# A change to a kernel

A Trainium2 kernel in raw Bass. Each change is traced through the code before it is run; then its result is given, and at the end why.

## The inputs

From the reference program:

~~~python
kernel_name = 'mk_perceiver_d2_seqx_r2_6d8007'
~~~

The reference program's inputs, by name, type and shape:

~~~text
x: float32 [32, 32, 512]
ctx_1024: float32 [32, 257, 512]
L0_xattn_Wq: float32 [512, 512]
L0_xattn_bq: float32 [512]
L0_xattn_Wk: float32 [512, 512]
L0_xattn_bk: float32 [512]
L0_xattn_Wv: float32 [512, 512]
L0_xattn_bv: float32 [512]
L0_attn_ln_gamma: float32 [512]
L0_attn_ln_beta: float32 [512]
L0_attn_w_qkv: float32 [3072, 512]
L0_attn_w_out: float32 [512, 1024]
L0_attn_b_out: float32 [512]
L0_ffn_gate_w: float32 [16, 512]
L0_ffn_gate_bias: float32 [16]
L0_ffn_w1: float32 [16, 256, 512]
L0_ffn_w2: float32 [16, 512, 256]
L0_ffn_w3: float32 [16, 256, 512]
L0_ffn_ws1: float32 [256, 512]
L0_ffn_ws2: float32 [512, 256]
L0_ffn_ws3: float32 [256, 512]
L1_xattn_W_Q: float32 [512, 512]
L1_xattn_b_Q: float32 [512]
L1_xattn_W_K: float32 [512, 512]
L1_xattn_b_K: float32 [512]
L1_xattn_W_V: float32 [512, 512]
L1_xattn_b_V: float32 [512]
L1_xattn_W_O: float32 [512, 512]
L1_xattn_b_O: float32 [512]
L1_attn_wq: float32 [512, 64]
L1_attn_wk: float32 [512, 64]
L1_attn_wv: float32 [512, 64]
L1_attn_fcq_w: float32 [64, 1024]
L1_attn_fcq_b: float32 [1024]
L1_attn_fck_w: float32 [64, 1024]
L1_attn_fck_b: float32 [1024]
L1_attn_fcv_w: float32 [64, 1024]
L1_attn_fcv_b: float32 [1024]
L1_attn_fco_w: float32 [1024, 512]
L1_attn_fco_b: float32 [512]
L1_ffn_w12: float32 [8, 2048, 512]
L1_ffn_w3: float32 [8, 512, 1024]
L1_ffn_gate_w: float32 [8, 512]
~~~

## The kernel

This version passes the check below. Parts that the changes do not touch are left out, as marked.

~~~python
from contextlib import ExitStack
import numpy as np
import concourse.bass as bass
from concourse import mybir
F32 = mybir.dt.float32
F32R = mybir.dt.float32r
U32 = mybir.dt.uint32
ALU = mybir.AluOpType
ACT = mybir.ActivationFunctionType
AX_X = mybir.AxisListType.X
P = 128
B, NQ, D = 32, 32, 512
S = 257
SE = 258
T = B * NQ
NT = T // P
SEQ = P // NQ
DC = D // P
# ... lines 19 to 21 left out
HH = 8
# ... lines 23 to 28 left out
LEAD = 2
# ... lines 30 to 32 left out
F_SIZE, R_SIZE = 74 * 256, 69 * 256
# ... lines 34 to 37 left out
        self.engine, self.sem, self.done, self.turn, self.k, self.per = engine, sem, 0, 0, 0, 0
# ... lines 39 to 61 left out
def build(nc, d, out):
    with ExitStack() as ctx:
        def sb(name, shape, dt=F32):
            return ctx.enter_context(nc.sbuf_tensor(name, shape, dt))
        layer_sems = []
        def sem(name):
            layer_sems.append(nc.alloc_semaphore(name=name))
            return layer_sems[-1]
# ... lines 70 to 82 left out
        ident = sb("ident", [P, P])
# ... lines 84 to 87 left out
        banks = ctx.enter_context(nc.psum_tensor("banks", [P, 8, 512], F32))
        ones, earlier = sb("ones", [P, P], F32R), sb("earlier", [P, P], F32R)
        def mm3(psum, lh, ll, rh, rl, first=True, last=True):
            pe.matmul(psum, lh, rh, start=first, stop=False)
            pe.matmul(psum, lh, rl, start=False, stop=False)
            return pe.matmul(psum, ll, rh, start=False, stop=last)
# ... lines 94 to 100 left out
        def layer_norm(tag, affine=None, ahead=None, keep=None):
# ... lines 102 to 122 left out
            with nc.Block() as block:
# ... lines 124 to 134 left out
                def _(eng):
# ... lines 136 to 144 left out
                    if affine:
                        links.link(dve.tensor_tensor(var2, moments[:, :, 1], rstd[:], ALU.mult))
                        dve.tensor_tensor(var2, var2, rstd[:], ALU.mult).then_inc(s_mom, 1)
                        eng.wait_ge(s_root, 2)
                        links.link(dve.reciprocal(rstd2, root))
                        links.link(dve.tensor_tensor(rstd[:], rstd[:], rstd2, ALU.mult))
                        eng.wait_ge(affine[2], 32)
                    else:
                        dve.scalar_tensor_tensor(offset, moments[:, :, 0], -1.0, rstd[:], ALU.mult, ALU.mult).then_inc(s_off, 1)
                    def normalise(n):
                        wait_free(eng, n)
                        mean, r = moments[:, n, 0:1], rstd[:, n:n + 1]
                        if affine:
                            links.link(dve.scalar_tensor_tensor(xn[n % LX], x[:, n, :], mean, gain, ALU.subtract, ALU.mult))
                            ins = dve.scalar_tensor_tensor(xn[n % LX], xn[n % LX], r, shift, ALU.mult, ALU.add)
                        else:
                            ins = dve.tensor_scalar(xn[n % LX], x[:, n, :], mean, r, ALU.subtract, ALU.mult)
# ... lines 162 to 173 left out
                def _(eng):
# ... lines 175 to 189 left out
                    for n in range(NT):
                        eng.wait_ge(s_turned, n + 1)
                        act.activation(xh[:, :, n * P:(n + 1) * P], chunks(banks[:, n % L, :]), ACT.Copy).then_inc(s_hi, 1)
# ... lines 193 to 200 left out
                def _(eng):
                    for n in range(NT):
# ... lines 203 to 205 left out
                        for c in range(DC):
                            ins = pe.transpose(banks[:, n % L, c * P:(c + 1) * P], xn[n % LX][:, c * P:(c + 1) * P], ident[:])
                        ins.then_inc(s_turned, 1)
        def split_programs(tag, weights, staging):
# ... lines 210 to 213 left out
            def load(eng, which=range(len(weights))):
                for k in which:
# ... lines 216 to 218 left out
            def high(eng, which=range(len(weights))):
                for k in which:
                    eng.wait_ge(s_ld[k], 16)
                    act.activation(weights[k][0], staging[k % slots], ACT.Copy).then_inc(s_hi[k], 1)
            def low(eng, which=range(len(weights))):
                for k in which:
# ... lines 225 to 231 left out
        def gain_loads(eng=None):
            if eng is None:
# ... lines 234 to 238 left out
        def cross_one_head():
# ... lines 240 to 245 left out
            ct = [[f.take(DC, S) for _ in range(SEQ)], None]
            cl = [f.take(D) for _ in range(2)]
            f3 = f.at
            cn = [[Area(fa, F_SIZE, f2 + 2 * D * j).take(2, D) for j in range(SEQ)], None]
            u_row, away = f.take(D), f.take(D)
            n_area = Area(na, N_SIZE)
# ... lines 252 to 258 stand in the diff
                sem(f"xa_{n}") for n in ("x_loaded", "ident_made", "biases", "wq_loaded", "wk_loaded", "wv_loaded"))
            s_qh, s_kh, s_vh, s_ql, s_kl, s_vl = (
                sem(f"xa_{n}") for n in ("wq_high", "wk_high", "wv_high", "wq_low", "wk_low", "wv_low"))
            s_parts, s_bb, s_ur, s_urk, s_bbm, s_tk = (
                sem(f"xa_{n}") for n in ("bias_parts", "bias_product", "u_row", "u_row_kept", "bias_sum", "through_k"))
            s_fold, s_mh, s_ml, s_links0, s_links1 = (
                sem(f"xa_{n}") for n in ("folded", "m_high", "m_low", "links0", "links1"))
            s_mom, s_root, s_xn, s_turned, s_hi, s_lo, s_mm, s_out = (
                sem(f"xa_{n}") for n in ("moments", "root", "normed", "turned", "high", "low", "product", "taken"))
# ... lines 268 to 278 stand in the diff
            wv, r_values = (r.take(DC, D), r.take(DC, D)), r.at
            m = r.take(DC, D), r.take(DC, D)
            with nc.sbuf_tensor("ra_fold", [P, R_FOLD], F32R) as ra2:
                r = Area(ra2, R_FOLD)
                wq, wk = (r.take(DC, D), r.take(DC, D)), (r.take(DC, D), r.take(DC, D))
                bq_parts, bk_wide = r.take(DC, 2), (r.take(DC, P), r.take(DC, P))
                with nc.Block() as block:
                    @block.sync
                    def _(eng):
                        eng.dma_start(staging[0], columns(d["L0_xattn_WqT"])).then_inc(s_wq, 16)
                        eng.dma_start(staging[1], columns(d["L0_xattn_WkT"])).then_inc(s_wk, 16)
# ... lines 290 to 298 stand in the diff
                    def _(eng):
                        pool.memset(ident[:], 0.0).then_inc(s_id, 1)
                        pool.memset(epst[:], LN_EPS)
                        pool.memset(plain, 1.0).then_inc(s_id, 1)
                        eng.wait_ge(s_id, 2)
                        pool.affine_select(out=ident[:], in_=ident[:], compare_op=ALU.not_equal, fill=1.0,
# ... lines 305 to 311 left out
                    def _(eng):
# ... lines 313 to 316 left out
                        act.activation(wq[0], staging[0], ACT.Copy).then_inc(s_qh, 1)
                        eng.wait_ge(s_wk, 16)
                        act.activation(wk[0], staging[1], ACT.Copy).then_inc(s_kh, 1)
                        eng.wait_ge(s_ur, 1)
                        act.activation(u_row, banks[:, 0, :], ACT.Copy).then_inc(s_urk, 1)
                        for c in range(DC):
# ... lines 323 to 326 left out
                            act.activation(m[0][:, c, :], banks[:, MB + c, :], ACT.Copy).then_inc(s_mh, 1)
                        for n in range(NT):
                            eng.wait_ge(s_turned, n + 1)
                            act.activation(xh[:, :, n * P:(n + 1) * P], chunks(banks[:, n % L, :]), ACT.Copy).then_inc(s_hi, 1)
                        eng.wait_ge(s_wv, 16)
                        act.activation(wv[0], staging[2], ACT.Copy).then_inc(s_vh, 1)
                    @block.vector
                    def _(eng):
# ... lines 335 to 345 left out
                        dve.tensor_tensor(product, bq, bk, ALU.mult).then_inc(s_parts, 1)
                        eng.wait_ge(s_qh, 1)
                        dve.tensor_tensor(wq[1], staging[0], wq[0].bitcast(F32), ALU.subtract).then_inc(s_ql, 1)
                        eng.wait_ge(s_kh, 1)
                        dve.tensor_tensor(wk[1], staging[1], wk[0].bitcast(F32), ALU.subtract).then_inc(s_kl, 1)
# ... lines 351 to 358 left out
                        def normalise(n):
                            if n >= L:
                                eng.wait_ge(s_turned, n - L + 1)
                            dve.tensor_scalar(xn[n % L], x[:, n, :], moments[:, n, 0:1], rstd[:, n:n + 1], ALU.subtract,
                                              ALU.mult).then_inc(s_xn, 1)
# ... lines 364 to 379 left out
                    def _(eng):
                        eng.wait_ge(s_ql, 1)
# ... lines 382 to 388 left out
                        eng.wait_ge(s_kl, 1)
# ... lines 390 to 395 left out
                        def turn(n):
# ... lines 397 to 399 left out
                            for c in range(DC):
                                ins = pe.transpose(banks[:, n % L, c * P:(c + 1) * P], xn[n % L][:, c * P:(c + 1) * P], ident[:])
# ... lines 402 to 417 left out
            with nc.sbuf_tensor("fa_cross", [P, F_CROSS], F32) as fa2:
                f = Area(fa2, F_CROSS)
                ct[1] = [f.take(DC, S) for _ in range(SEQ)]
                cn[1] = [f.take(2, D) for _ in range(SEQ)]
                with nc.Block() as block:
# ... lines 423 to 429 stand in the diff
                        eng.wait_ge(s_tk, 1)
                        links.link(dve.reduce_sum(through_k, banks[:, MB + 3, 0:2 * DC].rearrange("p (c k) -> p c k", k=2), AX_X))
                        for j, (h, c) in enumerate(jobs):
                            eng.wait_ge(s_mm, j + 1)
# ... lines 434 to 437 left out
                            links.link(dve.scalar_tensor_tensor(away, x[:, j, :], moments[:, j, 0:1], u_row, ALU.subtract,
                                                                ALU.mult))
                            links.link(dve.reduce_sum(shift[:, j:j + 1], away, AX_X))
                        links.link(dve.tensor_tensor(shift, shift, rstd[:], ALU.mult))
# ... lines 442 to 459 left out
                pr = [f.take(S) for _ in range(2)]
                pt = [f.take(3, P) for _ in range(2)]
                own, last = f.take(SEQ), [f.take(SEQ) for _ in range(2)]
# ... lines 463 to 468 stand in the diff
                with nc.Block() as block:
                    @block.sync
                    def _(eng):
                        gain_loads(eng)
                        with eng.Fori(0, NT // 2 - 1) as i:
# ... lines 474 to 482 stand in the diff
                        eng.wait_ge(s_own, 1)
                        pool.affine_select(out=own, in_=own, compare_op=ALU.is_ge, fill=0.0, base=0,
                                           pattern=[[-NQ, SEQ]], channel_multiplier=1).then_inc(s_own, 1)
                        eng.wait_ge(s_own, 2)
                        pool.affine_select(out=own, in_=own, compare_op=ALU.is_gt, fill=0.0, base=NQ,
                                           pattern=[[NQ, SEQ]], channel_multiplier=-1).then_inc(s_own, 1)
                    @block.scalar
                    def _(eng):
                        def q_tile(n, u):
                            eng.wait_ge(s_sc, SEQ * n + SEQ)
                            act.activation(qg[u], qp[:, :, bass.ts(n, P)], ACT.Copy).then_inc(s_qg, 1)
                        def exps(n, u):
                            eng.wait_ge(s_bias, n + 1)
                            act.activation(pr[u], banks[:, u, 0:S], ACT.Exp, bias=bias[:, u:u + 1], scale=scale,
                                           accum_out=rs[:, u:u + 1]).then_inc(s_exp, 1)
# ... lines 498 to 513 stand in the diff
                    def _(eng):
                        links = Links(eng, s_links)
                        eng.sem_inc(s_pt, LEAD)
                        eng.sem_inc(s_a, LEAD)
                        eng.sem_inc(s_al, 1)
                        eng.sem_inc(s_xa, 1)
                        def softmax_top(n, u):
# ... lines 521 to 524 left out
                            dve.tensor_scalar(bias[:, u:u + 1], top[:, u:u + 1], sh, -scale, ALU.subtract,
                                              ALU.mult).then_inc(s_bias, 1)
                        def last_p(n, u):
                            eng.wait_ge(s_exp, n + 1 + LEAD)
                            dve.tensor_scalar(last[u], own, pr[u][:, S - 1:S], None, ALU.mult).then_inc(s_last, 1)
# ... lines 530 to 544 stand in the diff
                            dve.tensor_tensor(x[:, n, :], x[:, n, :], a[u], ALU.add).then_inc(s_xa, 1)
                            row_statistics(eng, s_xa, n + 2, s_passed, n)
                        links.enter(0, 4)
                        softmax_top(0, 0)
# ... lines 549 to 573 left out
                    def _(eng):
                        eng.sem_inc(s_sc, 2 * SEQ)
                        eng.sem_inc(s_pv, SEQ)
                        def scores(n, u, k):
                            eng.wait_ge(s_qg, n + 1)
                            eng.wait_ge(s_exp, n + 1)
                            for j in range(SEQ):
                                eng.wait_ge(s_ctxT[u][j], 16 * k + 16)
                            for c in range(DC):
                                for j in range(SEQ):
                                    ins = pe.matmul(banks[NQ * j:NQ * j + NQ, u, 0:S], qg[u][:, c, NQ * j:NQ * j + NQ],
                                                    ct[u][j][:, c, :], start=c == 0, stop=c == DC - 1)
                                    if c == DC - 1:
# ... lines 587 to 606 stand in the diff
                                        ins.then_inc(s_pv, 1)
                        def turn_a(n, u):
                            eng.wait_ge(s_a, n + 1 + LEAD)
                            eng.wait_ge(s_al, n + 1)
                            for c in range(DC):
                                ins = pe.transpose(banks[:, 6, c * P:(c + 1) * P], a[u][:, c * P:(c + 1) * P], ident[:])
                            ins.then_inc(s_at, 1)
                        def values(n, u):
                            eng.wait_ge(s_al, n + 2)
                            eng.wait_ge(s_xa, n + 1)
                            for c in range(DC):
                                ins = mm3(banks[:, 7, :], at[u][0][:, c, :], at[u][1][:, c, :], wv[0][:, c, :],
# ... lines 619 to 634 stand in the diff
                        p_ctx(NT - 1, 1, NT // 2 - 1)
                        values(NT - 2, 0)
                        turn_a(NT - 1, 1)
                        values(NT - 1, 1)
        def self_attention(tag, low_rank):
# ... lines 640 to 645 left out
            mask, ss = f.take(HH, NQ), [f.take(HH, NQ) for _ in range(2)]
# ... lines 647 to 674 left out
            def constants(eng):
                for u in range(2):
                    pool.memset(pb[u], 0.0)
                if not low_rank:
# ... lines 679 to 681 left out
                    for j in range(SEQ):
                        eng.wait_ge(s_c, j + 1)
                        m = mask[NQ * j:NQ * j + NQ]
                        pool.affine_select(out=m, in_=m, compare_op=ALU.is_ge, fill=0.0, base=0,
                                           pattern=[[0, HH], [-1, NQ]], channel_multiplier=1).then_inc(s_c, 1)
                    eng.wait_ge(s_c, SEQ + 1)
            if low_rank:
              with nc.Block() as block:
# ... lines 690 to 698 left out
                def _(eng):
                    for j, (h, k) in enumerate(jobs):
                        eng.wait_ge(s_mm, j + 1)
                        own = slice(0, DH if k else P)
                        act.activation((rqk, rv)[k][0][own, h * HALF:(h + 1) * HALF], banks[own, j, :],
                                       ACT.Copy).then_inc(s_hi, 1)
# ... lines 705 to 761 left out
        def half_of_heads(tag, low_rank, hh, scale, HD, EC, bo, pb, mask, ss, bqc, bkc, rqk, rv, buffers, programs,
# ... lines 763 to 824 left out
            sh, ex, pt = ([f.take(HH, NQ) for _ in range(2)] for _ in range(3))
            mx, sums, rinv = (f.take(2, HH) for _ in range(3))
# ... lines 827 to 842 left out
            def there(n):
                return not isinstance(n, int) or n < NT
            with nc.Block() as block:
# ... lines 846 to 870 left out
                def _(eng):
                    def qk_tile(n, u):
                        eng.wait_ge(s_s, n + 1)
                        act.activation(qg[u], qt[:, :, bass.ts(n, P)], ACT.Copy)
                        act.activation(kg[u], kt[:, :, bass.ts(n, P)], ACT.Copy).then_inc(s_qk, 1)
                    def exps(n, u):
                        eng.wait_ge(s_sh, n + 1)
                        act.activation(ex[u], sh[u], ACT.Exp, scale=scale).then_inc(s_ex, 1)
                    def keep_v(n, u):
                        eng.wait_ge(s_v, n + 1 + LEAD)
                        eng.wait_ge(s_o, n + 1)
                        act.activation(vg[u], chunks(banks[:, 4 * u, :]), ACT.Copy).then_inc(s_vg, 1)
                    def o_high(n, u):
                        eng.wait_ge(s_o, n + 1 + LEAD)
                        act.activation(ot[u][0], chunks(banks[:, 4 * u + 3, :]), ACT.Copy).then_inc(s_oh, 1)
                    def step(n, u):
# ... lines 887 to 889 left out
                        if there(n + 2):
                            exps(n + 2, u)
# ... lines 892 to 895 left out
                    def blocks(n, u):
                        eng.wait_ge(s_tr, n + 1)
                        for j in range(SEQ):
                            rows = slice(NQ * j, NQ * j + NQ)
                            ins = act.activation(pb[u][rows, :, rows], pt[u][rows], ACT.Copy)
# ... lines 901 to 903 left out
                    exps(0, 0)
                    exps(1, 1)
# ... lines 906 to 913 left out
                def _(eng):
                    links = Links(eng, s_links)
                    eng.sem_inc(s_xa, LEAD)
                    def shifted(n, u):
                        bs = banks[:, 4 * u + 1:4 * u + 3, 0:EC * NQ].rearrange("p k (h t) -> p k h t", h=EC)
                        def by_bank(ap):
                            return ap.rearrange("p (k h) t -> p k h t", k=2)
                        eng.wait_ge(s_s, n + 1 + LEAD)
# ... lines 922 to 929 left out
                        dve.tensor_tensor(by_bank(sh[u]), source, tops.unsqueeze(3).to_broadcast([P, 2, EC, NQ]),
# ... lines 931 to 935 left out
                    def turned(n, u):
                        eng.wait_ge(s_ex, n + 1)
                        links.link(dve.reduce_sum(sums[:, u, :], ex[u], AX_X))
                        links.link(dve.reciprocal(rinv[:, u, :], sums[:, u, :]))
                        links.link(dve.tensor_tensor(ex[u], ex[u], rinv[:, u, :].unsqueeze(2).to_broadcast([P, HH, NQ]),
                                                     ALU.mult))
                        dve.transpose(pt[u].rearrange("p h t -> p (h t)"), ex[u].rearrange("p h t -> p (h t)")).then_inc(s_tr, 1)
                    def add(n, u):
# ... lines 944 to 947 left out
                        if hh:
                            row_statistics(eng, s_xa, n + 1 + LEAD, s_passed, n)
# ... lines 950 to 963 left out
                def _(eng):
                    eng.sem_inc(s_s, LEAD)
                    eng.sem_inc(s_v, LEAD)
                    eng.sem_inc(s_o, LEAD)
                    def scores(n, u):
                        eng.wait_ge(s_qk, n + 1)
                        eng.sem_inc(s_began, 1)
                        for c in range(EC):
                            for j in range(SEQ):
                                own = slice(NQ * j, NQ * j + NQ)
                                for k in range(2):
                                    rows = slice(DH * k, DH * k + DH)
                                    ins = pe.matmul(banks[own, 4 * u + 1 + k, c * NQ:(c + 1) * NQ],
# ... lines 977 to 1015 left out
        class Plan:
# ... lines 1017 to 1045 left out
            def place(self, n):
                e, q = divmod(n, self.units)
# ... lines 1048 to 1058 left out
        def routing(tag, plan, norm, w):
# ... lines 1060 to 1078 left out
            def compare(links, v, n, dst):
# ... lines 1080 to 1086 left out
                links.link(dve.tensor_tensor(b4, b4, tri[:, 0:n, 0:n].unsqueeze(1).to_broadcast([P, NT, n, n]),
                                             ALU.mult))
# ... lines 1089 to 1101 left out
            def gate_highs(eng, which):
                if which:
                    eng.wait_ge(s_ld, 32 if layer == 0 else 16)
                    act.activation(gate_high, gate, ACT.Copy).then_inc(s_gate, 1)
# ... lines 1106 to 1123 left out
            with nc.Block() as block:
# ... lines 1125 to 1128 left out
                def _(eng):
                    eng.wait_ge(s_mm, 1)
                    act.activation(logits[0:E].rearrange("e (h t) -> e h t", h=NHALF), banks[0:E, 4:4 + NHALF, :],
                                   ACT.Copy).then_inc(s_act, 1)
# ... lines 1133 to 1140 left out
                def _(eng):
                    links = Links(eng, s_links)
                    eng.wait_ge(s_tri, 2)
                    if layer == 0:
# ... lines 1145 to 1149 left out
                        links.link(dve.tensor_scalar(gk, gm, -1.0, FAR, ALU.add, ALU.mult))
                        s4 = sel.rearrange("p t (g e) -> p t g e", g=G0)
                        shape = [P, NT, G0, E // G0]
                        links.link(dve.tensor_tensor(s4, s4, gm.unsqueeze(3).to_broadcast(shape), ALU.mult))
# ... lines 1154 to 1164 left out
                    else:
                        eng.wait_ge(s_act, 2)
                        eng.wait_ge(s_kept, 1)
                        links.link(dve.tensor_tensor(lg, kept.bitcast(F32), sc, ALU.mult))
                        links.link(dve.reduce_sum(sm, lg, AX_X))
                        links.link(dve.reciprocal(mx, sm))
                        links.link(dve.tensor_tensor(t1, lg, mx.unsqueeze(2).to_broadcast([P, NT, E]), ALU.mult))
                        weight = t1
                    for k in range(K):
                        ins = dve.scalar_tensor_tensor(choice_weight[:, k, :, :], rank, float(k), weight, ALU.is_equal, ALU.mult)
# ... lines 1175 to 1214 left out
        def experts(tag, plan, w, to=None):
# ... lines 1216 to 1280 left out
            with nc.Block() as block:
# ... lines 1282 to 1332 left out
                def _(eng):
                    def weights_high(n):
                        if n < R:
                            raw, s_landed, count = plan.raw(n)
                            eng.wait_ge(s_landed, count)
                            act.activation(ring(n)[0], raw, ACT.Copy).then_inc(s_hi, 1)
                    def load_rows(j):
                        if j < plan.routed:
                            eng.dma_start(xt[j % 2], plan.sorted[j * P:(j + 1) * P, :]).then_inc(s_rows[j % 2], 16)
                    def rows_high(j):
                        if j < plan.routed:
                            eng.wait_ge(s_turned, j + 1)
                            act.activation(gh[j % 2], chunks(banks[:, XB, :]), ACT.Copy).then_inc(s_xh, 1)
                            load_rows(j + 2)
                    def keep_y(i):
                        kind, j = tiles[i]
                        if kind == "routed":
# ... lines 1350 to 1352 left out
                            act.activation(ys[j % 2], banks[:, YB + i % 2, :], ACT.Copy).then_inc(s_kept, 1)
# ... lines 1354 to 1401 left out
                def _(eng):
# ... lines 1403 to 1407 left out
                    def tables(eng):
# ... lines 1409 to 1440 left out
                        for h in range(plan.offsets):
                            links.link(dve.tensor_tensor(chosen, tile_end,
                                                         plan.rank_offset[:, h, 0:E].unsqueeze(1).to_broadcast(shape), ALU.mult))
# ... lines 1444 to 1464 left out
                    for i, (kind, j) in enumerate(tiles):
                        for q in range(U):
# ... lines 1467 to 1470 left out
                            dve.tensor_tensor(hf[b], banks[:, HB + b, P:2 * P], sg[b], ALU.mult).then_inc(s_hf, 1)
# ... lines 1472 to 1492 left out
                def _(eng):
                    eng.sem_inc(s_y, U)
                    def turn(j):
# ... lines 1496 to 1498 left out
                        for c in range(DC):
                            cols = slice(c * P, (c + 1) * P)
                            ins = pe.transpose(banks[:, XB, cols], xt[j % 2][:, cols], ident[:])
                        ins.then_inc(s_turned, 1)
                    class Weights:
# ... lines 1504 to 1514 left out
                        def part(self, q, low, at, n):
                            base = self.at[q // plan.group]
                            start = q % plan.group * UNIT + low * 3 * D + at
                            if isinstance(base, int):
                                return weights[:, base + start:base + start + n]
                            return weights[:, bass.ds(base + start, n)]
                    def up(i, q, wt, which):
                        kind, j = tiles[i]
                        n = U * i + q
                        if 0 in which:
# ... lines 1525 to 1529 left out
                        for c in which:
# ... lines 1531 to 1537 left out
                        if DC - 1 in which:
                            ins.then_inc(s_h, 1)
                    def turn_h(n, q):
# ... lines 1541 to 1543 left out
                        pe.transpose(banks[:, TB + q % 2, 0:P], hf[q % 2], ident[:]).then_inc(s_ht, 1)
# ... lines 1545 to 1589 left out
        def cross_heads():
# ... lines 1591 to 1594 left out
            own, spread, diag, v_last = f.take(4), f.take(P), f.take(NQ), f.take(DC, B)
            qg = [f.take(DC, NQ) for _ in range(2)]
# ... lines 1597 to 1613 left out
            with nc.Block() as block:
# ... lines 1615 to 1647 left out
                def _(eng):
                    eng.wait_ge(s_b, 96)
                    for j, job in enumerate(jobs):
                        eng.wait_ge(s_mm, j + 1)
                        if job is None:
                            dve.reduce_sum(diag, ident[:].rearrange("p (h q) -> p q h", h=4), AX_X)
# ... lines 1654 to 1661 left out
                def _(eng):
                    eng.wait_ge(s_w[0], 1)
                    for j, job in enumerate(jobs):
                        if j >= NB:
                            eng.wait_ge(s_out, j - NB + 1)
                        if job is None:
# ... lines 1668 to 1683 left out
            p_last = [f.take(DC, NQ) for _ in range(2)]
            o_last = f.take(DC, NQ)
            pr = [f.take(DC, SE) for _ in range(2)]
            pt, ot = f.take(2, D), f.take(DC, P)
            mx, bias, rs, rinv = (f.take(2, DC) for _ in range(4))
# ... lines 1689 to 1691 left out
            (s_ch, s_cl, s_kp, s_vp, s_k, s_v, s_qb, s_sc, s_bias, s_ex, s_rinv, s_pn, s_t, s_ta, s_td, s_pv,
# ... lines 1693 to 1700 left out
            with nc.Block() as block:
# ... lines 1702 to 1709 left out
                def _(eng):
                    eng.sem_inc(s_cl, LEAD)
# ... lines 1712 to 1714 left out
                    def step(m, u, after):
                        eng.wait_ge(s_sc, m + 1)
                        pool.tensor_copy(qg[u], qt[:, :, bass.ts(m, NQ)]).then_inc(s_qb, 1)
# ... lines 1718 to 1720 left out
                        pool.tensor_tensor(pr[u][:, :, 0:S], pr[u][:, :, 0:S],
                                           rinv[:, u, :].unsqueeze(2).to_broadcast([P, DC, S]),
                                           ALU.mult).then_inc(s_pn, 1)
                        eng.wait_ge(s_pn, m + 1)
                        eng.sem_inc(s_norm, 1)
                        shape = [P, DC, NQ]
                        pool.tensor_tensor(p_last[u], diag.unsqueeze(1).to_broadcast(shape),
                                           pr[u][:, :, S - 1:S].to_broadcast(shape), ALU.mult).then_inc(s_pl, 1)
# ... lines 1729 to 1736 left out
                def _(eng):
                    def ctx_high(half, n, u):
                        eng.wait_ge(s_ld[u], 16 * half + 16)
                        if not (isinstance(n, int) and n < LEAD):
                            eng.wait_ge(s_vp, 2 * n)
                        act.activation(cx[u][0], stg[u], ACT.Copy).then_inc(s_ch, 1)
# ... lines 1743 to 1749 left out
                    def exps(m, u):
                        eng.wait_ge(s_bias, m + 1)
                        for c in range(DC):
                            ins = act.activation(pr[u][:, c, 0:S], banks[:, SC + c, 0:S], ACT.Exp,
                                                 bias=bias[:, u, c:c + 1], scale=scale, accum_out=rs[:, u, c:c + 1])
                        ins.then_inc(s_ex, 1)
                    def keep_p(n):
                        eng.wait_ge(s_t, 2 * n + 1)
                        act.activation(pt[:, 0, :], banks[:, T0, :], ACT.Copy).then_inc(s_ta, 1)
                    def step(g, j, after, after2):
# ... lines 1760 to 1765 left out
                        if after:
                            exps(n + 1, (j + 1) % 2)
                    def tile_out(g):
                        eng.wait_ge(s_o, SEQ * g + (SEQ + 1))
                        eng.wait_ge(s_y, g + 1)
                        act.activation(oh, ot, ACT.Copy).then_inc(s_oh, 1)
# ... lines 1772 to 1775 left out
                    exps(0, 0)
# ... lines 1777 to 1784 left out
                def _(eng):
                    links = Links(eng, s_links)
                    def keep_v(m, u):
                        for k in range(2):
                            eng.wait_ge(s_vp, 2 * m + (k + 1 + LEAD))
                            if k == 0:
                                eng.wait_ge(s_pv, m + 1)
                            dve.tensor_tensor(v[u][:, k, :], banks[:, k, :], bvb, ALU.add).then_inc(s_v, 1)
                    def tops(m, u):
                        eng.wait_ge(s_sc, m + 1 + LEAD)
                        links.link(dve.reduce_max(mx[:, u, :], banks[:, SC:SC + DC, 0:S], AX_X))
                        dve.tensor_scalar(bias[:, u, :], mx[:, u, :], -scale, None, ALU.mult).then_inc(s_bias, 1)
                    def sums(m, u):
                        eng.wait_ge(s_ex, m + 1)
                        dve.reciprocal(rinv[:, u, :], rs[:, u, :]).then_inc(s_rinv, 1)
                    def step(g, j, after):
# ... lines 1801 to 1804 left out
                        dve.tensor_copy(pt[:, 1, :], banks[:, T1, :]).then_inc(s_td, 1)
                        eng.wait_ge(s_bc, n + 1)
                        dve.tensor_tensor(o_last, banks[:, 0, 0:P].rearrange("p (c q) -> p c q", c=DC),
                                          v_last[:, :, bass.ds(n, 1)].to_broadcast([P, DC, NQ]), ALU.mult).then_inc(s_ol1, 1)
# ... lines 1809 to 1811 left out
                        eng.wait_ge(s_pv, n + 1 + LEAD)
# ... lines 1813 to 1815 left out
                        dve.tensor_tensor(ot[:, :, NQ * j:NQ * j + NQ], o, o_last, ALU.add).then_inc(s_o, 1)
# ... lines 1817 to 1839 left out
                def _(eng):
                    eng.sem_inc(s_vp, 2)
                    eng.sem_inc(s_y, 1)
                    eng.sem_inc(s_sc, LEAD)
                    eng.sem_inc(s_pv, LEAD)
                    def keys_values(m, u, before=None):
                        eng.wait_ge(s_cl, m + 1 + LEAD)
                        if not (isinstance(m, int) and m == 0):
# ... lines 1848 to 1857 left out
                        if before is not None:
# ... lines 1859 to 1866 left out
                    def scores(m, u):
                        eng.wait_ge(s_qb, m + 1)
                        eng.wait_ge(s_k, DC * m + DC)
                        if not (isinstance(m, int) and m == 0):
# ... lines 1871 to 1879 left out
                    def turn(g, j, after):
# ... lines 1881 to 1885 left out
                        for k in range(2):
                            for c in range(DC):
                                ins = pe.transpose(banks[:, (T0, T1)[k], c * P:(c + 1) * P],
                                                   pr[u][:, c, k * P:(k + 1) * P], ident[:])
# ... lines 1890 to 1895 left out
                    def p_v(g, j):
# ... lines 1897 to 1900 left out
                        for i in range(DC):
                            for k in range(2):
                                for c in range(DC):
                                    own, cols = slice(XD * c, XD * c + XD), slice(i * P + XD * c, i * P + XD * c + XD)
                                    ins = pe.matmul(banks[own, T1, i * NQ:(i + 1) * NQ], v[u][:, k, cols], pt[:, k, cols],
                                                    start=k == 0, stop=k == 1)
                        ins.then_inc(s_pv, 1)
# ... lines 1908 to 1932 left out
        for part in ("AB", "C", "DE", "F"):
            if not set(part) & set(d.get("stages", "ABCDEF")):
                continue
            with ExitStack() as stack:
                def area(name, shape, dt=F32):
                    return stack.enter_context(nc.sbuf_tensor(f"{name}_{part}", shape, dt))
                if part in ("C", "F"):
# ... lines 1940 to 1945 left out
                    with ExitStack() as opening:
                        xh, xl = ((stack if part == "C" else opening).enter_context(
                            nc.sbuf_tensor(f"{name}_{part}", [P, DC, T], F32R)) for name in ("xh", "xl"))
# ... lines 1949 to 1951 left out
                    with nc.sbuf_tensor(f"weights_{part}", [P, plan.slots * UNIT], F32R) as weights:
# ... lines 1953 to 1957 left out
                else:
                    xh, xl = (area(name, [P, DC, T], F32R) for name in ("xh", "xl"))
                    fa, na = area("fa", [P, F_SIZE]), area("na", [P, N_SIZE])
                    if part == "AB":
                        with nc.sbuf_tensor("ra_cross", [P, R_CROSS], F32R) as ra1:
# ... lines 1963 to 1978 left out
def layouts(i):
# ... lines 1980 to 1983 left out
            return w.reshape(-1, P, DC, P).transpose(0, 3, 2, 1)
        dn = t(down).reshape(-1, P, D)
        both = np.stack([up(up1), up(up2)], axis=3).reshape(-1, P, 2 * D)
        return np.ascontiguousarray(np.concatenate([both, dn], axis=2))
# ... lines 1988 to 1994 stand in the diff
        "L0_xattn_WkT": t(i["L0_xattn_Wk"]),
        "L0_xattn_WqT": t(i["L0_xattn_Wq"]),
        "L0_attn_w_qkvT": t(i["L0_attn_w_qkv"]),
# ... lines 1998 to 2020 left out
def kernel(**inputs):
# ... lines 2022 to 2030 left out
    return r.results[0]["out_x"].reshape(B, NQ, D)
~~~

## The check

Each version is built for the chip and then run in the instruction-level simulator with its race detector on. The run must end, and the outputs must be finite and agree with the reference within bounds. A version can fail by a data race, a semaphore race, a deadlock, NaN or inf, wrong values, a read of memory that it has not written, or a refusal by the build. The simulator fills memory that was never written with NaN and refuses most reads of bytes that still belong to an earlier tile.

## Change 1, to the kernel above

~~~diff
--- before.py
+++ after.py
@@ -252,7 +252,6 @@
             xn = [n_area.take(D) for _ in range(4)]
             root = n_area.take(NT)
             s_ctxT = [[sem(f"xa_ctxT{u}{j}") for j in range(SEQ)] for u in range(2)]
-            s_ctx = [[sem(f"xa_ctx{u}{j}") for j in range(SEQ)] for u in range(2)]
             s_cl = [sem(f"xa_last_rows{u}") for u in range(2)]
             s_sc, s_pv = sem("xa_scores"), sem("xa_pv")
             s_x, s_id, s_b, s_wq, s_wk, s_wv = (
@@ -268,11 +267,8 @@
             def load_turned(eng, n, u):
                 for j in range(SEQ):
                     eng.dma_start(ct[u][j], d["ctxT"][SEQ * n + j]).then_inc(s_ctxT[u][j], 16)
-            def load_rows(eng, n, u):
+            def load_last(eng, n, u):
                 eng.dma_start(cl[u][0:SEQ, :], d["ctxLast"][bass.ds(SEQ * n, SEQ), :]).then_inc(s_cl[u], 16)
-                for j in range(SEQ):
-                    eng.dma_start(cn[u][j], d["ctx"][SEQ * n + j, 0:2 * P, :]
-                                  .rearrange("(k p) e -> p k e", p=P)).then_inc(s_ctx[u][j], 16)
             jobs = [(h, c) for h in range(NHALF) for c in range(DC)]
             L, MB = 4, 4
             r = Area(ra1, R_CROSS)
@@ -290,9 +286,7 @@
                         eng.dma_start(x[:], d["x"].rearrange("(t p) d -> p t d", p=P)).then_inc(s_x, 16)
                         eng.dma_start(staging[2], columns(d["L0_xattn_Wv"])).then_inc(s_wv, 16)
                         load_turned(eng, 0, 0)
-                        eng.wait_ge(s_ql, 1)
-                        eng.wait_ge(s_kl, 1)
-                        load_rows(eng, 0, 0)
+                        load_last(eng, 0, 0)
                         eng.wait_ge(s_x, 16)
                         eng.wait_ge(s_b, 48)
                     @block.gpsimd
@@ -423,7 +417,7 @@
                     @block.sync
                     def _(eng):
                         load_turned(eng, 1, 1)
-                        load_rows(eng, 1, 1)
+                        load_last(eng, 1, 1)
                     @block.vector
                     def _(eng):
                         links = Links(eng, s_links1)
@@ -463,6 +457,8 @@
                 a = [f.take(D) for _ in range(2)]
                 mx, top, bias, rs, rinv = (f.take(2) for _ in range(5))
                 s_passed, s_own, s_last = (sem(f"xa_{n}") for n in ("passed", "own", "p_last"))
+                s_nt, s_nk = sem("xa_rows_turned"), sem("xa_rows_kept")
+                ROWS = 2 * SEQ
                 (s_qg, s_bias, s_exp, s_tp, s_pt, s_a, s_at, s_ah, s_al, s_o, s_xa, s_links) = (
                     sem(f"xa_{n}") for n in ("q_tile", "bias", "exp", "p_turned", "p_kept", "a_kept",
                                              "a_turned", "a_high", "a_low", "out", "x_added", "links"))
@@ -474,9 +470,10 @@
                             for u in range(2):
                                 n = 2 * i + u
                                 eng.wait_ge(s_sc, SEQ * n + 3 * SEQ)
+                                eng.wait_ge(s_nt, ROWS * n + ROWS)
                                 load_turned(eng, n + 2, u)
                                 eng.wait_ge(s_pv, SEQ * n + 2 * SEQ)
-                                load_rows(eng, n + 2, u)
+                                load_last(eng, n + 2, u)
                     @block.gpsimd
                     def _(eng):
                         pool.memset(own, 1.0).then_inc(s_own, 1)
@@ -498,16 +495,30 @@
                         def a_high(n, u):
                             eng.wait_ge(s_at, n + 1)
                             act.activation(at[u][0], chunks(banks[:, 6, :]), ACT.Copy).then_inc(s_ah, 1)
+                        def keep_rows(n, u, which):
+                            for g in which:
+                                eng.wait_ge(s_nt, ROWS * n + (g + 1))
+                                if g == 0 and not (isinstance(n, int) and n < 2):
+                                    eng.wait_ge(s_pv, SEQ * n)
+                                act.activation(cn[u][g // 2][:, g % 2, :], banks[:, (3, 5)[g % 2], :],
+                                               ACT.Copy).then_inc(s_nk, 1)
                         eng.sem_inc(s_exp, LEAD)
                         q_tile(0, 0)
                         q_tile(1, 1)
+                        keep_rows(0, 0, range(0, 4))
                         exps(0, 0)
+                        keep_rows(0, 0, range(4, ROWS))
                         exps(1, 1)
+                        keep_rows(1, 1, range(ROWS))
                         with act.Fori(0, NT // 2 - 1) as i:
                             for u in range(2):
-                                q_tile(2 * i + u + 2, u)
-                                exps(2 * i + u + 2, u)
+                                n = 2 * i + u + 2
+                                keep_rows(n, u, range(0, 2))
+                                q_tile(n, u)
+                                keep_rows(n, u, range(2, 4))
+                                exps(n, u)
                                 a_high(2 * i + u, u)
+                                keep_rows(n, u, range(4, ROWS))
                         a_high(NT - 2, 0)
                         a_high(NT - 1, 1)
                     @block.vector
@@ -530,15 +541,15 @@
                         def keep_p(n, u):
                             eng.wait_ge(s_tp, n + 1)
                             dve.reciprocal(rinv[:, u:u + 1], rs[:, u:u + 1])
-                            dve.tensor_copy(pt[u][:, 0:2, :], banks[:, 2 + u, 0:2 * P].rearrange("p (k t) -> p k t", k=2))
-                            dve.tensor_copy(pt[u][0:SEQ, 2, :], banks[0:SEQ, 2 + u, 2 * P:3 * P]).then_inc(s_pt, 1)
+                            dve.tensor_copy(pt[u][:, 0:2, :], banks[:, 2, 0:2 * P].rearrange("p (k t) -> p k t", k=2))
+                            dve.tensor_copy(pt[u][0:SEQ, 2, :], banks[0:SEQ, 2, 2 * P:3 * P]).then_inc(s_pt, 1)
                         def a_low(n, u):
                             eng.wait_ge(s_ah, n + 1)
                             dve.tensor_tensor(at[u][1], chunks(banks[:, 6, :]), at[u][0].bitcast(F32),
                                               ALU.subtract).then_inc(s_al, 1)
                         def keep_a(n, u):
                             eng.wait_ge(s_pv, SEQ * n + 2 * SEQ)
-                            dve.tensor_scalar(a[u], banks[:, 4 + u, :], rinv[:, u:u + 1], None, ALU.mult).then_inc(s_a, 1)
+                            dve.tensor_scalar(a[u], banks[:, 4, :], rinv[:, u:u + 1], None, ALU.mult).then_inc(s_a, 1)
                         def add(n, u):
                             eng.wait_ge(s_o, n + 1)
                             links.link(dve.tensor_tensor(a[u], banks[:, 7, :], bv, ALU.add))
@@ -587,20 +598,28 @@
                                         ins.then_inc(s_sc, 1)
                         def turn_p(n, u):
                             eng.wait_ge(s_last, n + 1)
-                            eng.wait_ge(s_pt, n + 1)
+                            eng.wait_ge(s_pt, n + LEAD)
                             for k in range(2):
-                                pe.transpose(banks[:, 2 + u, k * P:(k + 1) * P], pr[u][:, k * P:(k + 1) * P], ident[:])
-                            pe.transpose(banks[0:SEQ, 2 + u, 2 * P:3 * P], last[u], ident[:]).then_inc(s_tp, 1)
+                                pe.transpose(banks[:, 2, k * P:(k + 1) * P], pr[u][:, k * P:(k + 1) * P], ident[:])
+                            pe.transpose(banks[0:SEQ, 2, 2 * P:3 * P], last[u], ident[:]).then_inc(s_tp, 1)
+                        def turn_rows(n, u, which):
+                            for g in which:
+                                j, k = divmod(g, 2)
+                                if not (isinstance(n, int) and ROWS * n + g < 2):
+                                    eng.wait_ge(s_nk, ROWS * n + (g - 1))
+                                for c in range(DC):
+                                    ins = pe.transpose(banks[:, (3, 5)[k], c * P:(c + 1) * P],
+                                                       ct[u][j][:, c, k * P:(k + 1) * P], ident[:])
+                                ins.then_inc(s_nt, 1)
                         def p_ctx(n, u, i):
                             eng.wait_ge(s_pt, n + 1 + LEAD)
-                            eng.wait_ge(s_a, n + 1)
+                            eng.wait_ge(s_a, n + LEAD)
                             eng.wait_ge(s_cl[u], 16 * i + 16)
-                            for j in range(SEQ):
-                                eng.wait_ge(s_ctx[u][j], 16 * i + 16)
-                            pe.matmul(banks[:, 4 + u, :], pt[u][0:SEQ, 2, :], cl[u][0:SEQ, :], start=True, stop=False)
+                            eng.wait_ge(s_nk, ROWS * n + ROWS)
+                            pe.matmul(banks[:, 4, :], pt[u][0:SEQ, 2, :], cl[u][0:SEQ, :], start=True, stop=False)
                             for k in range(2):
                                 for j in range(SEQ):
-                                    ins = pe.matmul(banks[NQ * j:NQ * j + NQ, 4 + u, :],
+                                    ins = pe.matmul(banks[NQ * j:NQ * j + NQ, 4, :],
                                                     pt[u][:, k, NQ * j:NQ * j + NQ], cn[u][j][:, k, :],
                                                     start=False, stop=k == 1)
                                     if k == 1:
@@ -619,16 +638,24 @@
                                           wv[1][:, c, :], c == 0, c == DC - 1)
                             ins.then_inc(s_o, 1)
                         scores(0, 0, 0)
+                        turn_rows(0, 0, range(0, 4))
                         scores(1, 1, 0)
+                        turn_rows(0, 0, range(4, ROWS))
                         turn_p(0, 0)
+                        turn_rows(1, 1, range(0, 2))
                         p_ctx(0, 0, 0)
+                        turn_rows(1, 1, range(2, ROWS))
                         with pe.Fori(0, NT // 2 - 1) as i:
                             for u in range(2):
                                 n = 2 * i + u + 1
                                 scores(n + 1, u, i + 1)
+                                turn_rows(n + 1, u, range(0, 2))
                                 turn_p(n, 1 - u)
+                                turn_rows(n + 1, u, range(2, 4))
                                 turn_a(n - 1, u)
+                                turn_rows(n + 1, u, range(4, 6))
                                 p_ctx(n, 1 - u, i + u)
+                                turn_rows(n + 1, u, range(6, ROWS))
                                 values(n - 1, u)
                         turn_p(NT - 1, 1)
                         turn_a(NT - 2, 0)
@@ -1988,7 +2015,6 @@
     ctx = i["ctx_1024"]
     a = {
         "x": i["x"].reshape(T, D),
-        "ctx": ctx,
         "ctxT": t(ctx).reshape(B, DC, P, S).transpose(0, 2, 1, 3),
         "ctxLast": ctx[:, S - 1, :],
         "ctxLastT": ctx[:, S - 1, :].T.reshape(DC, P, B).transpose(1, 0, 2),
~~~

### Trace

**Step 1. Inventory, in diff order.**
- Semaphores: `s_ctx[u][j]` is removed.
- `load_rows` becomes `load_last`: only `cl[u]` is loaded, and the DMAs into `cn[u][j]` go.
- Opening block, sync: the waits `s_ql >= 1` and `s_kl >= 1` go, and `load_last(eng, 0, 0)` stands there.
- Second block, sync: `load_last(eng, 1, 1)`.
- New `s_nt`, `s_nk`, `ROWS = 2 * SEQ` = 8.
- Sync loop: an extra wait on `s_nt` before `load_turned(n + 2)`.
- Scalar: `keep_rows` copies banks 3 and 5 into `cn[u]`, placed among `q_tile`, `exps` and `a_high`.
- Vector: `keep_p` reads bank 2 for both u, `keep_a` reads bank 4 for both u.
- Tensor: `turn_p` writes bank 2 only, `p_ctx` writes bank 4 only, with `s_pt` and `s_a` waits raised by one; `turn_rows` is added on banks 3 and 5.
- Host: `"ctx"` leaves the input dictionary.

**Step 2. Removed waits in the opening block.** Does `load_last(0, 0)` overwrite `staging`? `cl` comes from `f.take(D)` directly after `ct[0]`, in the same running area, and `ct[0]` is loaded there with no wait on the splits. `cn[0]` is placed back at `f2 + 2 * D * j`, an overlay, so the two removed waits fit that buffer. The definition of `staging` is left out. Its first write to `cn[0]` is now `keep_rows` in a later block, past the `s_ql` and `s_kl` work. The printed placement gives no conflict for `cl`.

**Step 3. Turned rows, contents and legality.** `ct[u][j][:, c, k*P:(k+1)*P]` is [128 features, 128 rows]. Its transpose lands at columns c*128 of bank 3 (k=0) or 5 (k=1), filling 512 fp32, one bank. `keep_rows` writes `cn[u][g // 2][:, g % 2, :]`, matching `divmod(g, 2)`. Row 256 stays with `cl`. ScalarE may read PSUM and write SBUF; operands are F32 with an F32 `ident`. Values match the old row load.

**Step 4. Banks 3 and 5 reuse.** For n=0, g=2 (bank 3) the wait is `s_nk >= 1`, so g=0 has been kept. For n=1, g=0 it is `s_nk >= 7`: kept items 0 to 6, item 6 being the last in bank 3. For n=1, g=1 it is 8, covering item 7 in bank 5. Each wait covers the previous user of its bank.

**Step 5. Banks 2 and 4 now shared.** `turn_p(1)` waits `s_pt >= 3`; with the preset 2 that is `keep_p(0)` finished. `p_ctx(1)` waits `s_a >= 3`, which is `keep_a(0)` finished. `turn_p(0)` and `p_ctx(0)` wait for 2, the preset. Both banks are read out before rewriting.

**Step 6. `cn` and `ct` overwrites.** `keep_rows(2, 0)` at g=0 waits `s_pv >= 8`: preset 4 plus the four increments of `p_ctx(0)`. `p_ctx(0)` waits `s_nk >= 8`. `load_turned(2)` waits `s_sc >= 12` (preset 8 plus scores(0)) and `s_nt >= 8`. The added reader of `ct[0]` is covered by that second wait.

**Step 7. Prologue by hand.** ACT runs `q_tile(0)` (`s_sc >= 4`, preset 8) and `q_tile(1)` (`s_sc >= 8`), so `s_qg` = 2. PE runs `scores(0)` and turns items 0 to 3, with `s_nk` 1 and 2 supplied by ACT's first `keep_rows`. `scores(1)` needs `s_qg >= 2` and `s_exp >= 2`, both present. Items 4 to 7 need `s_nk` 3 to 6; the later ones come after `exps(0)`, whose scores are already done. `turn_p(0)` needs `s_last >= 1`, from `last_p(0)`, which waits for `exps(0)`. Items 8 and 9 need 7 and 8. `p_ctx(0)` needs `s_pt >= 3` from `keep_p(0)`. Items 10 to 15 need `s_nk` 9 to 14, supplied by `keep_rows(1, 1)` after `exps(1)`. The vector engine's order is partly left out, but nothing printed closes a cycle here. PE leaves the prologue having issued 16 row turns, `s_nt` = 16 at most.

**Step 8. First loop trip, i=0, u=0.** On ACT, `n = 2 * i + u + 2` = 2, and the first call is `keep_rows(n, u, range(0, 2))`. It executes `eng.wait_ge(s_nt, ROWS * n + (g + 1))`, that is `s_nt >= 17`. Only afterwards comes `q_tile(n, u)`, whose copy increments `s_qg` from 2 to 3.

On PE, `n = 2 * i + u + 1` = 1, and the first call is `scores(n + 1, u, i + 1)`, that is scores(2, 0, 1). Its first line is `eng.wait_ge(s_qg, n + 1)`, which is `s_qg >= 3`. The call that would bring `s_nt` to 17, `turn_rows(n + 1, u, range(0, 2))`, stands after it.

**Step 9. Can something break that cycle?** Is `s_qg` preset? The printed presets are `s_exp` on ACT, `s_pt`, `s_a`, `s_al`, `s_xa` on DVE, and `s_sc`, `s_pv` on PE; `s_qg` has none. The value 3 also denotes a true dependence, since scores(2) reads `qg[0]`, which `q_tile(2)` refills. Is `s_nt` at 17 by another route? Its only increments are in `turn_rows`: 8 for tile 0 and 8 for tile 1. Could the engines pass over the blocked wait? The Trainium skill's PSUM page calls the ScalarE queue strict FIFO and lets TensorE pull only LDWEIGHTS forward, with MATMULs starting in program order, so neither engine reaches the needed increment. In the old loop `q_tile(2)` came first on ACT and waited only for `s_sc >= 12`, finished by scores(0); the new call ahead of it creates the cycle.

**Step 10. The remaining places.** A middle trip has the same pairing: `keep_rows(n)` needs `8n + 1`, while PE holds at `8n` until `q_tile(n)`. The tail's `p_ctx(NT - 1)` would need `s_nk >= 64`, matching 8 tiles of 8, but is not reached. The sync loop can load `ctxT` for tile 2, which does not release `s_qg`. Dropping `"ctx"` removes an input whose shown reader has gone.

**Step 11. Weighing.** Bank reuse, buffer reuse and values close. The ACT and PE programs are forecast to stop at the first trip of their loops: ACT on `s_nt >= 17`, PE on `s_qg >= 3`, each holding the other's increment behind its own wait. This does not depend on timing, and no earlier fault was established. A deadlock is expected.

Verdict before the run: it deadlocks (chance of passing: 3 in 100).

### Result

The version deadlocked.

~~~text
DeadlockException: Deadlock detected!
simulate(): machine quiescent with 6 timeline(s) still parked — deadlock:
  Core 0: PE waits for ACT, ACT waits for PE.
  The program has branches, so an instruction said to be still to come may never run.
  Core 0: PE is stuck at I-1156 (EventSemaphore): xa_q_tile (Sem148) is 2 and must be >= 3. ACT I-728 (Activation, kernel.py:490) would add 1, but comes 6 instructions after I-712, where ACT is stuck; 1 more instruction would add to it.
  Core 0: ACT is stuck at I-712 (RegisterAlu, just before kernel.py:503): xa_rows_turned (Sem146) is 16 and must be >= 17. PE I-1193 (Matmult, kernel.py:611) would add 1, but comes 24 instructions after I-1156, where PE is stuck; 15 more instructions would add to it.
  Core 0: PL is stuck at I-1485 (EventSemaphore, just before kernel.py:227): barrier_Pool_Activation_PE_DVE_SP_gather (Sem96) is 0 and must be >= 4. SP I-1482 (Drain, just before kernel.py:218) would add 1, but comes 5 instructions after I-42183, where SP is stuck; 95 more instructions would add to it.
  Core 0: DVE is stuck at I-863 (TensorReduce, kernel.py:533): xa_scores (Sem110) is 16 and must be >= 20. PE I-1179 (Matmult, kernel.py:595) would add 1, but comes 16 instructions after I-1156, where PE is stuck; 7 more instructions would add to it.
  Core 0: SP is stuck at I-42183 (FusedRegOps, just before kernel.py:271): xa_pv (Sem111) is 8 and must be >= 12. PE I-1259 (Matmult, kernel.py:622) would add 1, but comes 67 instructions after I-1156, where PE is stuck; 11 more instructions would add to it.
~~~

## Trying a fix

Step 8 found it: ACT's wait for `xa_rows_turned` >= 17 is the first call of its trip, `keep_rows(2)`, and PE's wait for `xa_q_tile` >= 3 opens `scores(2)`. Calling `q_tile(n, u)` first cuts the cycle where it arose; DVE, SP and PL only wait downstream.

~~~diff
--- before.py
+++ after.py
@@ -514,6 +514,6 @@
                             for u in range(2):
                                 n = 2 * i + u + 2
+                                q_tile(n, u)
                                 keep_rows(n, u, range(0, 2))
-                                q_tile(n, u)
                                 keep_rows(n, u, range(2, 4))
                                 exps(n, u)
~~~

`q_tile(2)` needs only `s_sc` 12, which `scores(0)` supplies, so `scores(2)` and items 16 and 17 follow. Items 18 to 21 need `s_nk` 17 to 20, kept before `exps(2)`; items 22 and 23 need 21 and 22, kept after `a_high(0)`, whose `turn_a(0)` PE has passed. Counts and buffers stay the same. The residual risk is the partly printed vector order and any race that the deadlock hid. Chance of passing: 92 in 100.

The patched version passed the check.

The run confirms that the ACT and PE loops end and that the partly printed vector order closes no cycle, and the simulator found no race behind the deadlock; the patched version was not run on a chip. The swap cures the fault and gives up nothing: the `s_sc` count that `q_tile` waits for is already met. PE's `turn_rows` could instead precede `scores`, with the `s_ctxT` wait carried along; that was not run.

## Why change 1 failed

The rule comes from the code: each engine meets its own waits in program order, so an increment that stands behind a blocked wait cannot release the other engine. Before the change, `q_tile` opened ACT's trip and waited only for scores that were already issued. A skill page adds that ScalarE is strict FIFO and that only LDWEIGHTS moves forward on TensorE, so a chip would hang too.

The trace in hindsight. Steps 8 and 9 decided it, and both hold. The failing run also settles the prologue doubt of step 7, where the vector order is partly left out: all 16 row turns were counted and `xa_pv` stood at 8, so the prologue's `p_ctx(0)` ran. Step 2 rested on the left-out placement of `staging`. In the failing run the reuse of banks 3 and 5 in step 4 ran only in the prologue, and the reuse of banks 2 and 4 in step 5 and the rewriting of `cn` in step 6 were not reached. SP had already passed the `ct` reloads for tiles 2 and 3. The patched version ran all of these places, and the tail of step 10, with no race or wrong value.

To carry over. When waits and copies are interleaved into two engines' loops, write both call orders side by side for the first trip with the prologue's semaphore totals. Check that neither engine waits for an increment that the other issues only after its own blocked wait; when a read moves ahead of a call, carry along the load waits that the call held.
